# A change to a kernel

A Trainium2 kernel in raw Bass. Each change is traced through the code before it is run; then its result is given, and at the end why.

## The inputs

The reference program's inputs, by name, type and shape:

~~~text
L0_attn_x: float32 [16, 256, 128]
L0_attn_Wq: float32 [128, 128]
L0_attn_Wk: float32 [128, 128]
L0_attn_Wv: float32 [128, 128]
L0_attn_Wp: float32 [128, 128]
L0_attn_bp: float32 [128]
L0_attn_conv_w: float32 [128, 3]
L0_attn_conv_b: float32 [128]
L0_ffn_router_w: float32 [128, 8]
L0_ffn_router_b: float32 [8]
L0_ffn_gate_w: float32 [8, 128, 344]
L0_ffn_up_w: float32 [8, 128, 344]
L0_ffn_down_w: float32 [8, 344, 128]
L0_ffn_sh_gate_w: float32 [128, 344]
L0_ffn_sh_up_w: float32 [128, 344]
L0_ffn_sh_down_w: float32 [344, 128]
~~~

## The kernel

This version passes the check below. Parts that the changes do not touch are left out, as marked.

~~~python
from contextlib import ExitStack
import numpy as np
import concourse.bass as bass
from concourse import mybir
F32 = mybir.dt.float32
F32R = mybir.dt.float32r
I32 = mybir.dt.int32
ALU = mybir.AluOpType
ACT = mybir.ActivationFunctionType
AX = mybir.AxisListType
P = 128
BY_ACT = [0, 1, 4, 5]
NORM_VAR = [3, 11]
class Turn:
    def __init__(self, n, k, r, least):
        self.n, self.k, self.r, self.least = n, k, r, least
    def past(self, depth):
        if isinstance(self.n, int):
            return self.n >= depth
        assert self.least >= depth
        return True
def pipeline(eng, total, lag, ring, step, after={}, loop=True, peeled=1, first=0):
    def at(s, r, k, least):
        def turn(d):
            if isinstance(s, int):
                n = s - d
                return Turn(n, n % ring, n // ring, n) if 0 <= n < total else None
            return Turn(s - d, (k - d) % ring, r + (k - d) // ring, least - d)
        return turn
    def alone(steps):
        for s in steps:
            step(at(s, 0, s % ring, s))
            if s in after:
                after[s]()
    alone(range(first, peeled * ring if loop else total))
    if loop:
        with eng.Fori(peeled, total // ring) as r:
            for k in range(ring):
                step(at(r * ring + k, r, k, peeled * ring + k))
        if total - 1 in after:
            after[total - 1]()
    alone(range(total, total + lag))
def first_turn(d=0):
    return Turn(0, 0, 0, 0) if d == 0 else None
class Chain:
    def __init__(self, eng, sem, start=0, hold=None):
        self.eng, self.sem, self.n, self.hold = eng, sem, start, hold
    def link(self, ins):
        self.n = self.n + 1
        ins.then_inc(self.sem, 1)
        self.eng.wait_ge(self.sem, self.n)
        if self.hold is not None:
            self.eng.sem_inc(self.hold, 1)
def build(nc, x, wqT, wkvT, wpT, bp, conv_w, conv_b, router_w, router_b,
          gate_w, up_w, down_w, sh_gate_w, sh_up_w, sh_down_w, out, slots, pair_out):
    B, S, D = x.shape
    NT = B * S // P
    G = 4
    NG = NT // G
    GT = G * P
    BG = GT // S
    TB = S // P
    HEADS = 16
    HD = D // HEADS
    E, _, F = gate_w.shape
    FC = [P, P, F - 2 * P]
    NC = len(FC)
    TILES = NT * 2 + E
    REC = D + 4
    LOW, ROW, HIGH = slice(0, 2 + D), slice(2, 2 + D), slice(2, REC)
    GU = 2 * F
    WCOLS = 2 * GU + NC * 2 * P
    TOK = NT * P
    EPS = 1e-5
    assert D == P and len(FC) == 3 and 0 < FC[2] <= P and TILES % 8 == 0
    with ExitStack() as ctx:
        def sb(name, shape, dt=F32):
            return ctx.enter_context(nc.sbuf_tensor(name, shape, dt))
        def sem(name):
            return ctx.enter_context(nc.semaphore(name))
        acc = sb("acc", [P, NT, D])
        rec = sb("rec", [P, NT, REC])
        xT = sb("xT", [P, NT * P])
        W = sb("W", [P, E + 1, WCOLS], F32R)
# ... lines 85 to 91 left out
        before = sb("before", [P, P])
# ... lines 93 to 106 left out
        tile_ends = sb("tile_ends", [P, 2, TILES])
        tile_expert = sb("tile_expert", [P, TILES], I32)
        slot_lo = sb("slot_lo", [P, NT], I32)
        slot_hi = sb("slot_hi", [P, NT], I32)
        tile_no = sb("tile_no", [P, TILES])
        mv = sb("mv", [P, NT, 2])
        small = sb("small", [P, 14, NT])
        cols = sb("cols", [P, 6, E])
        counts_i = sb("counts_i", [P, 2, E], I32)
        dest = sb("dest", [P, 8], I32)
        wslot = sb("wslot", [P, 8])
        meta = sb("meta", [P, 4, 4])
        def area(base):
# ... lines 120 to 141 left out
        L = take(NT, E)
# ... lines 143 to 149 left out
        first = take(NT, E)
        pos = first
# ... lines 152 to 154 left out
        silu_s = take(NC, GT)
        h_s = take(NC, GT)
        y_s = take(G, D)
        FP = NC * P
# ... lines 159 to 164 left out
        xh_s = take(2, GT)
        xl_s = take(2, GT)
        hh_s = take(2 * NC, GT)
        hl_s = take(2 * NC, GT)
# ... lines 169 to 175 left out
        def w_down(e):
            return W[:, e, 2 * GU:WCOLS].rearrange("p (c w) -> p c w", c=NC)
        PS = ctx.enter_context(nc.psum_tensor("PS", [P, 8, 512], F32))
        y_psum = PS[:, 6:8, :].rearrange("p b (t w) -> p (b t) w", w=2 * P)
# ... lines 180 to 190 left out
        w_split = sem("w_split")
# ... lines 192 to 206 left out
        tiles_ready = sem("tiles_ready")
# ... lines 208 to 228 left out
        proj_added = sem("proj_added")
        sh_xh = sem("sh_xh")
        sh_xl = sem("sh_xl")
        sh_gu_mm = sem("sh_gu_mm")
        sh_silu = sem("sh_silu")
        sh_h = sem("sh_h")
        sh_hh = sem("sh_hh")
        sh_hl = sem("sh_hl")
        sh_y_mm = sem("sh_y_mm")
        sh_y_act = sem("sh_y_act")
        sh_step = sem("sh_step")
        sh_added = sem("sh_added")
        h_clear = sem("h_clear")
# ... lines 242 to 248 left out
        ex_hT_mm = sem("ex_hT_mm")
# ... lines 250 to 268 left out
        N_CONST = 8
        CLEARS = 9
        @block.sync
        def _(sp):
            for g in range(NG):
                sp.dma_start(acc[:, G * g:G * g + G, :], x_rows[:, G * g:G * g + G, :]).then_inc(x_in[g], 16)
            for dst, src in ((router_sb, router_w), (wq_sb, wqT), (wkv_sb, wkvT), (wp_sb, wpT), (cw, conv_w)):
                sp.dma_start(dst[:, :], src).then_inc(consts_in, 16)
            sp.dma_start(cb[:, :], conv_b.unsqueeze(1)).then_inc(consts_in, 16)
            sp.dma_start(rbias[:, :], router_b.partition_broadcast(P)).then_inc(consts_in, 16)
            sp.dma_start(bpb[:, :], bp.partition_broadcast(P)).then_inc(consts_in, 16)
            def load_weights(gate, up, down, k):
                sp.dma_start(stage[:, k, 0:F], gate).then_inc(stage_in[k], 16)
                sp.dma_start(stage[:, k, F:GU], up).then_inc(stage_in[k], 16)
                d = stage[:, k, GU:].rearrange("p (c w) -> p c w", c=NC)
                sp.dma_start(d[:, 0:2, :], down[0:2 * P, :].rearrange("(c p) w -> p c w", p=P)).then_inc(stage_in[k], 16)
                sp.dma_start(d[0:FC[2], 2, :], down[2 * P:F, :]).then_inc(stage_in[k], 16)
            sp.wait_ge(stage_clear, 1)
            load_weights(sh_gate_w, sh_up_w, sh_down_w, 0)
            load_weights(gate_w[0], up_w[0], down_w[0], 1)
            sp.wait_ge(pad_ready, 1)
            def clear_slots(i):
                n = TILES // CLEARS
                sp.dma_start(slot_rows[:, i * n:(i + 1) * n, :],
                             pad[:, :].unsqueeze(1).to_broadcast([P, n, REC])).then_inc(slots_cleared, 16)
            EARLY = CLEARS - (E - 2)
            for i in range(EARLY):
                clear_slots(i)
            for e in range(1, E):
                sp.wait_ge(w_split, e)
                load_weights(gate_w[e], up_w[e], down_w[e], (e + 1) % 2)
                if e >= 2:
                    clear_slots(EARLY + e - 2)
            sp.wait_ge(w_split, E + 1)
            sp.wait_ge(spread, 16 * 2 * NT)
            def xs_load(turn):
                t = turn(0)
                if t.past(2):
                    sp.wait_ge(ex_xT_mm, 4 * t.n - 4)
                    sp.sem_inc(sp_loads, 1)
                    sp.wait_ge(meta_ready, t.n - 1)
                    sp.sem_inc(sp_loads, 1)
                sp.dma_start(xs[:, 4 * t.k:4 * t.k + 4, :],
                             slot_rows[:, bass.ds(t.n * 4, 4), :]).then_inc(xs_in[t.k], 16)
            pipeline(sp, TILES // 4, 0, 2, xs_load)
            for j in range(4):
                sp.wait_ge(y_sent[j], 16 * TILES // 4)
            pair = pair_out.rearrange("(t p) d -> p t d", p=P)
            Q = NT // 4
            for j in range(4):
                sp.dma_start(xT[:, j * Q * P:(j + 1) * Q * P].rearrange("p (t d) -> p t d", d=D),
                             pair[:, j * Q:(j + 1) * Q, :]).then_inc(pair_in[j], 16)
                sp.dma_start(rec[:, j * Q:(j + 1) * Q, ROW],
                             pair[:, NT + j * Q:NT + (j + 1) * Q, :]).then_inc(pair_in[j], 16)
            for j in range(4):
                sp.wait_ge(fin_ready, j + 1)
                sp.dma_start(out_rows[:, j * Q:(j + 1) * Q, :], acc[:, j * Q:(j + 1) * Q, :]).then_inc(stored, 16)
            sp.wait_ge(stored, 64)
        @block.gpsimd
        def _(pool):
# ... lines 329 to 406 left out
            def send_step(turn):
# ... lines 408 to 411 left out
                for j in range(4):
                    if ahead and j == 2:
                        slot_data(ahead)
                    if t:
# ... lines 416 to 418 left out
                        pool.indirect_dma_start(out=pair_out,
                                                out_offset=bass.IndirectOffsetOnAxis(ap=dest[:, k:k + 1], axis=0),
                                                in_=y_buf[:, j, :], in_offset=None).then_inc(y_sent[j], 16)
            pipeline(pool, TILES // 4, 1, 2, send_step)
        @block.tensor
        def _(pe):
# ... lines 425 to 446 left out
            def products(out_ap, left, right):
# ... lines 448 to 450 left out
                return nc.tensor.matmul(out_ap, ll, rh, start=False, stop=True)
            def shared_gate_up(t, chunks):
                pe.wait_ge(sh_xl, t.n + 1)
                for c in chunks:
                    if t.past(1):
                        pe.wait_ge(sh_h, (t.n - 1) * NC + c + 1)
                    for which in range(2):
                        a = which * F + c * P
                        m = products(PS[0:FC[c], NC * which + c, :],
                                     (W[:, E, a:a + FC[c]], W[:, E, GU + a:GU + a + FC[c]]),
                                     (xh_s[:, t.k, :], xl_s[:, t.k, :]))
                    m.then_inc(sh_gu_mm, 1)
            def shared_begins():
                pe.wait_ge(w_split, 1)
                pe.wait_ge(kvm_ready, NG)
                shared_gate_up(first_turn(0), (0,))
            def attention_step(turn):
                if t := turn(0):
                    pe.wait_ge(xr_in[t.k], 16 * (t.r + 1))
                    if t.past(1):
                        pe.wait_ge(q_ready, t.n)
                    nc.tensor.matmul(PS[:, 0, :], wq_sb[:, :], xr[:, t.k, :], start=True, stop=True).then_inc(q_mm, 1)
                if t := turn(1):
                    pe.wait_ge(k_ready, t.n + 1)
                    pe.wait_ge(v_act, t.n + 1)
                    if t.past(1):
                        pe.wait_ge(kvm_ready, t.n)
                    for j in range(G):
                        b, i = j // TB, j % TB
                        m = nc.tensor.matmul(PS[:, 3, b * (D + 1):(b + 1) * (D + 1)], kb[:, t.k * G + j, :],
                                             vb[:, t.k * G + j, :], start=(i == 0), stop=(i == TB - 1))
                    m.then_inc(state_mm, 1)
                if t := turn(0):
                    for j in range(G):
                        m = nc.tensor.matmul(PS[:, 1 + j // 2, (j % 2) * 2 * D:(j % 2 + 1) * 2 * D],
                                             xr[:, t.k, j * P:(j + 1) * P], wkv_sb[:, :], start=True, stop=True)
                    m.then_inc(kv_mm, 1)
                if t := turn(2):
                    pe.wait_ge(attn_ready, t.n + 1)
                    if t.past(1):
                        pe.wait_ge(at_ready, t.n)
                    for j in range(G):
                        m = nc.tensor.transpose(PS[:, 6, j * P:(j + 1) * P], attn[:, j, :], ident[:, :])
                    m.then_inc(atT_mm, 1)
                    if isinstance(t.n, int) and t.n == NG - 1:
                        shared_gate_up(first_turn(0), range(1, NC))
                if t := turn(1):
                    pe.wait_ge(kvm_ready, t.n + 1)
                    pe.wait_ge(q_ready, t.n + 1)
                    if t.past(1):
                        pe.wait_ge(attn_ready, t.n)
                    for j in range(G):
                        w = D + HEADS
                        m = nc.tensor.matmul(PS[:, 4 + j // 2, (j % 2) * w:(j % 2 + 1) * w],
                                             qT[:, t.k, j * P:(j + 1) * P], kvm[:, t.k * BG + j // TB, :],
                                             start=True, stop=True)
                    m.then_inc(num_mm, 1)
                if t := turn(2):
                    pe.wait_ge(at_ready, t.n + 1)
                    if t.past(1):
                        pe.wait_ge(proj_added, t.n)
                    for j in range(G):
                        m = nc.tensor.matmul(PS[:, 7, j * D:(j + 1) * D], atT[:, t.k, j * P:(j + 1) * P], wp_sb[:, :],
                                             start=True, stop=True)
                    m.then_inc(proj_mm, 1)
            pipeline(pe, NG, 2, 2, attention_step, peeled=2,
                     after={0: count_tokens, 1: lambda: pe.wait_ge(counts_read, 1),
                            NG: shared_begins})
            def shared_step(turn):
                if t := turn(1):
                    shared_gate_up(t, range(NC))
                if y := turn(2):
                    pe.wait_ge(sh_hl, y.n * NC + NC)
                    if y.past(1):
                        pe.wait_ge(sh_added, y.n)
                    for j in range(G):
                        m = down(PS[:, 6 + j // 2, (j % 2) * 2 * P:(j % 2 + 1) * 2 * P], w_down(E),
                                 lambda c, h, j=j: (hh_s, hl_s)[h][0:FC[c], y.k * NC + c, j * P:(j + 1) * P])
                    m.then_inc(sh_y_mm, 1)
            def down(out_ap, wd, hidden):
                for c in range(NC):
                    nc.tensor.matmul(out_ap, hidden(c, 0), wd[0:FC[c], c, :], start=(c == 0), stop=False)
                    m = nc.tensor.matmul(out_ap[:, 0:D], hidden(c, 1), wd[0:FC[c], c, 0:P],
                                         start=False, stop=(c == NC - 1))
                return m
            def experts_of(first):
                return list(nc.values_load_multi_w_load_instructions(
                    tile_expert[0:1, bass.ds(first, 4)], engines=(mybir.EngineType.PE,), min_val=0, max_val=E - 1,
                    skip_runtime_bounds_check_because="a count of seven comparisons")[1])
            known = {}
            def expert_step(turn):
                if t := turn(1):
                    if t.k == 7:
                        known.update(enumerate(experts_of(t.n - 3), 4))
                    if t.k % 4 == 0:
                        known.update(enumerate(experts_of(t.n), t.k))
                if t := turn(0):
                    pe.wait_ge(xs_in[t.k // 4], 16 * (t.r + 1))
                    if t.past(1):
                        pe.wait_ge(ex_xl, t.n)
                    else:
                        pe.wait_ge(sh_h, NG * NC)
                    nc.tensor.transpose(PS[:, 4, 0:P], xs[:, t.k, ROW],
                                        ident[:, :]).then_inc(ex_xT_mm, 1)
                if t := turn(1):
                    w = W[:, bass.ds(known[t.k], 1), 0:2 * GU].rearrange("p e w -> p (e w)")
                    pe.wait_ge(ex_xl, t.n + 1)
                    if t.past(2):
                        pe.wait_ge(ex_h, t.n - 1)
                    p = t.k % 2
                    g, u = PS[:, p, 0:F], PS[:, 2 + p, 0:F]
                    nc.tensor.matmul(g, xh_e[:, p, :], w[:, 0:F], start=True, stop=False)
                    nc.tensor.matmul(g, xh_e[:, p, :], w[:, GU:GU + F], start=False, stop=False)
                    nc.tensor.matmul(u, xh_e[:, p, :], w[:, F:GU], start=True, stop=False)
                    nc.tensor.matmul(u, xh_e[:, p, :], w[:, GU + F:2 * GU], start=False, stop=False)
                    nc.tensor.matmul(g, xl_e[:, p, :], w[:, 0:F], start=False, stop=True)
                    nc.tensor.matmul(u, xl_e[:, p, :], w[:, F:GU], start=False, stop=True).then_inc(ex_gu_mm, 1)
                if t := turn(2):
                    pe.wait_ge(ex_h, t.n + 1)
                    if t.past(2):
                        pe.wait_ge(ex_hl, t.n - 1)
                    p = t.k % 2
                    for c in range(NC):
                        m = nc.tensor.transpose(PS[:, 6 + p, c * P:(c + 1) * P], h_e[:, p, c * P:(c + 1) * P], ident[:, :])
                    m.then_inc(ex_hT_mm, 1)
                if t := turn(3):
                    wd = W[:, bass.ds(known[t.k], 1), 2 * GU:WCOLS].rearrange("p e (c w) -> p (e c) w", c=NC)
                    pe.wait_ge(ex_hl, t.n + 1)
                    if t.past(1):
                        pe.wait_ge(ex_y, t.n)
                    p = t.k % 2
                    down(PS[:, 5, 0:2 * P], wd,
                         lambda c, h, p=p: (hh_e, hl_e)[h][0:FC[c], p, c * P:(c + 1) * P]).then_inc(ex_y_mm, 1)
            pipeline(pe, NG, 2, 2, shared_step, peeled=2, first=2,
                     after={NG: lambda: expert_step(first_turn)})
            pe.wait_ge(tiles_ready, 1)
            pe.wait_ge(w_split, E + 1)
            pe.wait_ge(h_clear, 1)
            pipeline(pe, TILES, 3, 8, expert_step, first=1)
        @block.scalar
        def _(act):
            def high_parts(turns):
                for n in turns:
                    act.wait_ge(stage_in[n % 2], 64 * (n // 2 + 1))
                    e = (n - 1) % (E + 1)
                    nc.scalar.copy(W[:, e, 0:GU], stage[:, n % 2, 0:GU])
                    nc.scalar.copy(w_down(e)[:, :, 0:P],
                                   stage[:, n % 2, GU:].rearrange("p (c w) -> p c w", c=NC)).then_inc(w_high_act, 1)
            def root(h):
                half = slice(h * NT // 2, (h + 1) * NT // 2)
                act.wait_ge(ln_step, NORM_VAR[h])
                nc.scalar.activation(small[:, 1, half], small[:, 0, half], ACT.Sqrt).then_inc(std_ready, 1)
            def norm_step(turn):
                t = turn(0)
                act.wait_ge(xT_mm, t.n + 1)
                nc.scalar.copy(xT[:, t.n * GT:(t.n + 1) * GT], PS[:, t.k, :]).then_inc(xT_out, 1)
            root(0)
            pipeline(act, NG, 0, 2, norm_step, loop=False,
# ... lines 609 to 613 left out
            def second_exponentials():
                act.wait_ge(shifted, 2)
                nc.scalar.activation(small[:, 5, :], small[:, 5, :], ACT.Exp).then_inc(exp_ready, 1)
                high_parts(BY_ACT[3:])
            def attention_step(turn):
                if t := turn(0):
                    act.dma_start(xr[:, t.k, :], xT[:, bass.ds(t.n * GT, GT)]).then_inc(xr_in[t.k], 16)
                if t := turn(1):
                    act.wait_ge(q_mm, t.n + 1)
                    if t.past(2):
                        act.wait_ge(num_mm, t.n - 1)
                    nc.scalar.activation(qT[:, t.k, :], PS[:, 0, :], ACT.Relu, scale=-1.0).then_inc(act_step, 1)
                    act.wait_ge(act_step, 2 * t.n + 1)
                    nc.scalar.activation(qT[:, t.k, :], qT[:, t.k, :], ACT.Exp, scale=-1.0).then_inc(q_act, 1)
                    act.wait_ge(kv_mm, t.n + 1)
                    if t.past(2):
                        act.wait_ge(state_mm, t.n - 1)
                    kk = kb[:, t.k * G:(t.k + 1) * G, :]
                    nc.scalar.activation(kk, kv_psum[:, :, 0:D], ACT.Relu, scale=-1.0).then_inc(act_step, 1)
                    nc.scalar.copy(vb[:, t.k * G:(t.k + 1) * G, 0:D], kv_psum[:, :, D:2 * D]).then_inc(v_act, 1)
                    act.wait_ge(act_step, 2 * t.n + 2)
                    nc.scalar.activation(kk, kk, ACT.Exp, scale=-1.0).then_inc(k_act, 1)
                if t := turn(1):
                    if t.past(2):
                        act.wait_ge(at_ready, t.n - 1)
                        act.sem_inc(act_holds, 1)
                    nc.scalar.activation(loc[:, t.k, :], xT[:, bass.ds(t.n * GT, GT)], ACT.Identity,
                                         bias=cb[:, 0:1], scale=cw[:, 1:2]).then_inc(loc_act, 1)
            act.wait_ge(xT_out, NG)
            pipeline(act, NG, 1, 2, attention_step, peeled=2,
                     after={0: first_exponentials, 1: second_exponentials})
            def shared_step(turn):
                if t := turn(3):
                    act.wait_ge(sh_y_mm, t.n + 1)
                    if t.past(1):
                        act.wait_ge(sh_added, t.n)
                    nc.scalar.copy(y_s, y_psum[:, :, P:2 * P]).then_inc(sh_y_act, 1)
                gu = turn(1)
                for c in range(NC + 1):
                    if gu and c < NC:
                        act.wait_ge(sh_gu_mm, gu.n * NC + c + 1)
                        if gu.past(1):
                            act.wait_ge(sh_h, (gu.n - 1) * NC + c + 1)
                        nc.scalar.activation(silu_s[0:FC[c], c, :], PS[0:FC[c], c, :], ACT.Silu).then_inc(sh_silu, 1)
                    if gu and c > 0:
                        act.wait_ge(sh_h, gu.n * NC + c)
                        if gu.past(2):
                            act.wait_ge(sh_y_mm, gu.n - 1)
                        f = FC[c - 1]
                        nc.scalar.copy(hh_s[0:f, gu.k * NC + c - 1, :], h_s[0:f, c - 1, :]).then_inc(sh_hh, 1)
                    if c == 0 and (t := turn(0)):
                        if t.past(2):
                            act.wait_ge(sh_gu_mm, NC * (t.n - 1))
                        nc.scalar.copy(xh_s[:, t.k, :], xT[:, bass.ds(t.n * GT, GT)]).then_inc(sh_xh, 1)
            def expert_step(turn):
                if t := turn(0):
                    act.wait_ge(ex_xT_mm, t.n + 1)
                    if t.past(2):
                        act.wait_ge(ex_gu_mm, t.n - 1)
                    p = t.k % 2
                    nc.scalar.copy(xh_e[:, p, :], PS[:, 4, 0:P]).then_inc(ex_xh, 1)
                if t := turn(1):
                    p = t.k % 2
                    act.wait_ge(ex_gu_mm, t.n + 1)
                    if t.past(2):
                        act.wait_ge(ex_h, t.n - 1)
                    nc.scalar.activation(silu_e[:, p, :], PS[:, p, 0:F], ACT.Silu).then_inc(ex_silu, 1)
                if t := turn(2):
                    p = t.k % 2
                    act.wait_ge(ex_hT_mm, t.n + 1)
                    if t.past(2):
                        act.wait_ge(ex_y_mm, t.n - 1)
                    nc.scalar.copy(hh_e[:, p, :], PS[:, 6 + p, 0:FP]).then_inc(ex_hh, 1)
                if t := turn(3):
                    p = t.k % 2
                    act.wait_ge(ex_y_mm, t.n + 1)
                    act.wait_ge(meta_ready, 2 * t.r + t.k // 4 + 1)
                    if t.past(2):
                        act.wait_ge(ex_y, t.n - 1)
                    nc.scalar.activation(y_half[:, p, :], PS[:, 5, P:2 * P], ACT.Copy,
                                         scale=wslot[:, t.k:t.k + 1]).then_inc(ex_y_act, 1)
            shared_step(first_turn)
            act.wait_ge(num_mm, NG)
            pipeline(act, NG, 3, 2, shared_step, peeled=2, first=1,
                     after={NG: lambda: expert_step(first_turn)})
            pipeline(act, TILES, 3, 8, expert_step, first=1)
        @block.vector
        def _(dve):
            V = nc.vector
            c = Chain(dve, ln_step)
            for h in range(2):
                half = slice(h * NT // 2, (h + 1) * NT // 2)
# ... lines 706 to 726 left out
                        m.then_inc(xn_ready, 1)
            c = Chain(dve, rt_step)
            def by_token(v):
                return v.unsqueeze(2).to_broadcast([P, NT, E])
            def by_expert(v):
                return v.unsqueeze(1).to_broadcast([P, NT, E])
            (m1, i1, m2, i2, ssum, e2, p1, p2, t1, t2, w1, w2, hi, lo) = (small[:, i, :] for i in range(14))
            dve.wait_ge(masks_ready, 1)
            dve.wait_ge(consts_in, 16 * N_CONST)
            dve.wait_ge(logits_mm, NG)
            c.link(V.tensor_tensor(L, PS[:, 4, 0:NT * E].rearrange("p (t e) -> p t e", e=E), by_expert(rbias[:, :]), ALU.add))
            c.link(V.tensor_reduce(m1, L, AX.X, ALU.max))
            V.tensor_tensor(ex, L, by_token(m1), ALU.subtract).then_inc(shifted, 1)
            def largest(values, m, i, mask):
                c.link(V.tensor_tensor(tmp, values, by_token(m), ALU.is_equal))
# ... lines 742 to 746 left out
            c.link(V.tensor_reduce(m2, L2, AX.X, ALU.max))
            V.tensor_tensor(e2, m2, m1, ALU.subtract).then_inc(shifted, 1)
            largest(L2, m2, i2, second)
            V.tensor_tensor(chosen, first, second, ALU.add).then_inc(chosen_ready, 1)
            n_tiles, ends, base = cols[:, 0, :], cols[:, 1, :], cols[:, 2, :]
            def experts_tiles():
                dve.wait_ge(exp_ready, 1)
                V.tensor_reduce(ssum, ex, AX.X, ALU.add)
                dve.wait_ge(counts_mm, 1)
                V.tensor_copy(totals, PS[:, 6, NT * E:2 * NT * E].rearrange("p (t e) -> p e t", e=E))
                V.tensor_copy(pos, PS[:, 6, 0:NT * E].rearrange("p (t e) -> p t e", e=E)).then_inc(counts_read, 1)
                dve.wait_ge(counts_read, 1)
                flat = "p e t -> p (e t)"
# ... lines 760 to 765 left out
                c.link(V.tensor_tensor_scan(ends, ones[:, 0:E], n_tiles, 0.0, ALU.mult, ALU.add))
            def pairs_slots():
                c.link(V.tensor_tensor(base, ends, n_tiles, ALU.subtract))
                c.link(V.tensor_scalar(base, base, float(P), None, ALU.mult))
                c.link(V.tensor_tensor(upto, upto, totals, ALU.subtract))
                c.link(V.tensor_tensor(upto, upto, base.unsqueeze(2).to_broadcast([P, E, NT]), ALU.add))
                c.link(V.tensor_tensor(pos, pos, upto.rearrange("p e t -> p t e"), ALU.add))
                c.link(V.tensor_tensor(pos, pos, chosen, ALU.mult))
                dve.wait_ge(bias_added, 1)
            def lower_and_higher():
                c.link(V.tensor_reduce(hi, pos, AX.X, ALU.max))
                c.link(V.tensor_reduce(lo, pos, AX.X, ALU.add))
                c.link(V.tensor_tensor(lo, lo, hi, ALU.subtract))
                V.tensor_scalar(slot_hi[:, :], hi, float(REC // 2), 1.0, ALU.mult, ALU.add)
                V.tensor_scalar(slot_lo[:, :], lo, float(REC // 2), None, ALU.mult)
                dve.wait_ge(exp_ready, 2)
                c.link(V.reciprocal(p1, ssum))
                c.link(V.tensor_tensor(p2, e2, p1, ALU.mult))
            def weights():
                c.link(V.scalar_tensor_tensor(t1, p1, 1e-20, p2, ALU.add, ALU.add))
                c.link(V.reciprocal(t2, t1))
                c.link(V.tensor_tensor(w1, p1, t2, ALU.mult))
                c.link(V.tensor_tensor(w2, p2, t2, ALU.mult))
                c.link(V.tensor_tensor(t1, i1, i2, ALU.is_lt))
                c.link(V.tensor_tensor(t2, i1, i2, ALU.is_gt))
                c.link(V.tensor_tensor(p1, w1, t1, ALU.mult))
                c.link(V.tensor_tensor(p2, w2, t2, ALU.mult))
                c.link(V.tensor_tensor(rec[:, :, 1], p1, p2, ALU.add))
                c.link(V.tensor_tensor(p1, w1, t2, ALU.mult))
                c.link(V.tensor_tensor(p2, w2, t1, ALU.mult))
                V.tensor_tensor(rec[:, :, REC - 1], p1, p2, ALU.add).then_inc(routed, 1)
            num_psum = [PS[:, 4 + b, 0:2 * (D + HEADS)].rearrange("p (t w) -> p t w", t=2) for b in range(2)]
            seq = "p (b s) -> p b s"
            def attention_step(turn):
                if t := turn(1):
                    dve.wait_ge(state_mm, t.n + 1)
                    if t.past(2):
                        dve.wait_ge(num_mm, t.n - 1)
                    st = PS[:, 3, 0:BG * (D + 1)].rearrange("p (b w) -> p b w", b=BG)
                    km = kvm[:, t.k * BG:(t.k + 1) * BG, :]
                    V.tensor_tensor(km[:, :, 0:D], st[:, :, 0:D], head_block[:, :, :].rearrange("p h d -> p (h d)")
                                    .unsqueeze(1).to_broadcast([P, BG, D]), ALU.mult)
                    V.tensor_tensor(km[:, :, D:D + HEADS], st[:, :, D:D + 1].to_broadcast([P, BG, HEADS]),
                                    head_rows[:, :].unsqueeze(1).to_broadcast([P, BG, HEADS]), ALU.mult).then_inc(kvm_ready, 1)
                if t := turn(0):
                    dve.wait_ge(q_act, t.n + 1)
                    V.scalar_tensor_tensor(qT[:, t.k, :], PS[:, 0, :], 0.0, qT[:, t.k, :],
                                           ALU.max, ALU.add).then_inc(q_ready, 1)
                if t := turn(2):
                    dve.wait_ge(atT_mm, t.n + 1)
                    dve.wait_ge(loc_ready, t.n + 1)
                    if t.past(2):
                        dve.wait_ge(proj_mm, t.n - 1)
                    V.tensor_tensor(atT[:, t.k, :], PS[:, 6, :], loc[:, t.k, :], ALU.add).then_inc(at_ready, 1)
                if t := turn(0):
                    dve.wait_ge(k_act, t.n + 1)
                    kk = kb[:, t.k * G:(t.k + 1) * G, :]
                    V.scalar_tensor_tensor(kk, kv_psum[:, :, 0:D], 0.0, kk, ALU.max, ALU.add).then_inc(k_ready, 1)
                if t := turn(1):
                    dve.wait_ge(num_mm, t.n + 1)
                    for b in range(2):
                        m = V.tensor_scalar(den[:, 2 * b:2 * b + 2, :], num_psum[b][:, :, D:D + HEADS], 1e-6, None, ALU.max)
                    m.then_inc(num_step, 1)
                    l3 = loc[:, t.k, :].rearrange(seq, s=S)
                    x3 = xT[:, bass.ds(t.n * GT, GT)].rearrange(seq, s=S)
                    dve.wait_ge(loc_act, t.n + 1)
                    V.scalar_tensor_tensor(l3[:, :, 1:S], x3[:, :, 0:S - 1], cw[:, 0:1], l3[:, :, 1:S],
                                           ALU.mult, ALU.add).then_inc(conv_step, 1)
                    dve.wait_ge(num_step, 2 * t.n + 1)
                    V.reciprocal(rden, den).then_inc(num_step, 1)
                    dve.wait_ge(conv_step, t.n + 1)
                    V.scalar_tensor_tensor(l3[:, :, 0:S - 1], x3[:, :, 1:S], cw[:, 2:3], l3[:, :, 0:S - 1],
                                           ALU.mult, ALU.add).then_inc(loc_ready, 1)
                    dve.wait_ge(num_step, 2 * t.n + 2)
                    if t.past(1):
                        dve.wait_ge(atT_mm, t.n)
                    for b in range(2):
                        m = V.tensor_tensor(attn[:, 2 * b:2 * b + 2, :].rearrange("p t (h d) -> p t h d", d=HD),
                                            num_psum[b][:, :, 0:D].rearrange("p t (h d) -> p t h d", d=HD),
                                            rden[:, 2 * b:2 * b + 2, :].unsqueeze(3).to_broadcast([P, 2, HEADS, HD]),
                                            ALU.mult)
                    m.then_inc(attn_ready, 1)
                if t := turn(2):
                    dve.wait_ge(proj_mm, t.n + 1)
                    a = acc[:, bass.ds(t.n * G, G), :].rearrange("p t d -> p (t d)")
                    V.tensor_tensor(a, PS[:, 7, :], a, ALU.add).then_inc(proj_added, 1)
            def shared_step(turn):
                if t := turn(3):
                    dve.wait_ge(sh_y_act, t.n + 1)
                    a = acc[:, bass.ds(t.n * G, G), :]
                    V.tensor_tensor(a, y_psum[:, :, 0:P], a, ALU.add).then_inc(sh_step, 1)
                    dve.wait_ge(sh_step, t.n + 1)
                    V.tensor_tensor(a, a, y_s, ALU.add).then_inc(sh_added, 1)
                gu = turn(1)
                for c in range(NC + 1):
                    if gu and c < NC:
                        f, m = FC[c], gu.n * NC + c
                        dve.wait_ge(sh_silu, m + 1)
                        if gu.past(1):
                            dve.wait_ge(sh_hl, m - NC + 1)
                        V.tensor_tensor(h_s[0:f, c, :], PS[0:f, NC + c, :], silu_s[0:f, c, :], ALU.mult).then_inc(sh_h, 1)
                    if gu and c > 0:
                        f, c1 = FC[c - 1], c - 1
                        dve.wait_ge(sh_hh, gu.n * NC + c)
                        V.tensor_tensor(hl_s[0:f, gu.k * NC + c1, :], h_s[0:f, c1, :],
                                        hh_s[0:f, gu.k * NC + c1, :].bitcast(F32), ALU.subtract).then_inc(sh_hl, 1)
                    if c == 0 and (t := turn(0)):
                        dve.wait_ge(sh_xh, t.n + 1)
                        V.tensor_tensor(xl_s[:, t.k, :], xT[:, bass.ds(t.n * GT, GT)], xh_s[:, t.k, :].bitcast(F32),
                                        ALU.subtract).then_inc(sh_xl, 1)
            pipeline(dve, NG, 2, 2, attention_step, peeled=2,
                     after={0: experts_tiles, 1: pairs_slots, 2: lower_and_higher, 3: weights,
                            NG - 1: lambda: shared_step(first_turn)})
            V.memset(h_e[:, :, F:FP], 0.0).then_inc(h_clear, 1)
            def expert_step(turn):
                if t := turn(0):
                    dve.wait_ge(ex_xh, t.n + 1)
                    p = t.k % 2
                    V.tensor_tensor(xl_e[:, p, :], PS[:, 4, 0:P], xh_e[:, p, :].bitcast(F32),
                                    ALU.subtract).then_inc(ex_xl, 1)
                if t := turn(1):
                    p = t.k % 2
                    dve.wait_ge(ex_silu, t.n + 1)
                    if t.past(2):
                        dve.wait_ge(ex_hT_mm, t.n - 1)
                    V.tensor_tensor(h_e[:, p, 0:F], PS[:, 2 + p, 0:F], silu_e[:, p, :], ALU.mult).then_inc(ex_h, 1)
                if t := turn(2):
                    p = t.k % 2
                    dve.wait_ge(ex_hh, t.n + 1)
                    V.tensor_tensor(hl_e[:, p, :], PS[:, 6 + p, 0:FP], hh_e[:, p, :].bitcast(F32),
                                    ALU.subtract).then_inc(ex_hl, 1)
                if t := turn(3):
                    p = t.k % 2
                    dve.wait_ge(ex_y_act, t.n + 1)
                    if t.past(4):
                        dve.wait_ge(y_sent[t.k % 4], 16 * (2 * t.r + t.k // 4))
                    V.scalar_tensor_tensor(y_buf[:, t.k % 4, :], PS[:, 5, 0:P],
                                           wslot[:, t.k:t.k + 1], y_half[:, p, :], ALU.mult, ALU.add).then_inc(ex_y, 1)
            pipeline(dve, NG, 3, 2, shared_step, peeled=2, first=1,
                     after={NG: lambda: expert_step(first_turn)})
            pipeline(dve, TILES, 3, 8, expert_step, first=1)
            Q = NT // 4
            for j in range(4):
                dve.wait_ge(pair_in[j], 32)
                a = acc[:, j * Q:(j + 1) * Q, :]
                V.tensor_tensor(a, a, xT[:, j * Q * P:(j + 1) * Q * P].rearrange("p (t d) -> p t d", d=D),
                                ALU.add).then_inc(fin_step, 1)
                dve.wait_ge(fin_step, j + 1)
                V.tensor_tensor(a, a, rec[:, j * Q:(j + 1) * Q, ROW], ALU.add).then_inc(fin_ready, 1)
_SHAPES = [("L0_attn_bp", None), ("L0_attn_conv_w", None), ("L0_attn_conv_b", None), ("L0_ffn_router_w", None),
           ("L0_ffn_router_b", None), ("L0_ffn_gate_w", None), ("L0_ffn_up_w", None), ("L0_ffn_down_w", None),
           ("L0_ffn_sh_gate_w", None), ("L0_ffn_sh_up_w", None), ("L0_ffn_sh_down_w", None)]
def kernel(**inputs):
# ... lines 919 to 922 left out
    def dram(name, a):
        a = np.ascontiguousarray(a)
        arrays[name] = a
        return nc.dram_tensor(name, a.shape, mybir.dt.from_np(a.dtype), kind="ExternalInput").ap()
# ... lines 927 to 931 left out
    out = nc.dram_tensor("out", x.shape, F32, kind="ExternalOutput").ap()
    tokens, d = x.shape[0] * x.shape[1], x.shape[2]
    n_slots = (2 * tokens // P + inputs["L0_ffn_gate_w"].shape[0]) * P
    slots = nc.dram_tensor("slots", (n_slots, d + 4), F32, kind="Internal").ap()
    pair_out = nc.dram_tensor("pair_out", (2 * tokens + n_slots, d), F32, kind="Internal").ap()
# ... lines 937 to 940 left out
~~~

## The check

Each version is built for the chip and then run in the instruction-level simulator with its race detector on. The run must end, and the outputs must be finite and agree with the reference within bounds. A version can fail by a data race, a semaphore race, a deadlock, NaN or inf, wrong values, a read of memory that it has not written, or a refusal by the build. The simulator fills memory that was never written with NaN and refuses most reads of bytes that still belong to an earlier tile.

## Change 1, to the kernel above

~~~diff
--- before.py
+++ after.py
@@ -40,8 +40,12 @@
         if total - 1 in after:
             after[total - 1]()
     alone(range(total, total + lag))
-def first_turn(d=0):
-    return Turn(0, 0, 0, 0) if d == 0 else None
+def item(n, ring):
+    return Turn(n, n % ring, n // ring, n)
+def single(n, d, ring):
+    return lambda at: item(n, ring) if at == d else None
+def known(t, n):
+    return isinstance(t.n, int) and t.n == n
 class Chain:
     def __init__(self, eng, sem, start=0, hold=None):
         self.eng, self.sem, self.n, self.hold = eng, sem, start, hold
@@ -110,7 +114,7 @@
         slot_hi = sb("slot_hi", [P, NT], I32)
         tile_no = sb("tile_no", [P, TILES])
         mv = sb("mv", [P, NT, 2])
-        small = sb("small", [P, 14, NT])
+        small = sb("small", [P, 16, NT])
         cols = sb("cols", [P, 6, E])
         counts_i = sb("counts_i", [P, 2, E], I32)
         dest = sb("dest", [P, 8], I32)
@@ -463,7 +467,7 @@
             def shared_begins():
                 pe.wait_ge(w_split, 1)
                 pe.wait_ge(kvm_ready, NG)
-                shared_gate_up(first_turn(0), (0,))
+                shared_gate_up(item(0, 2), (0,))
             def attention_step(turn):
                 if t := turn(0):
                     pe.wait_ge(xr_in[t.k], 16 * (t.r + 1))
@@ -492,8 +496,8 @@
                     for j in range(G):
                         m = nc.tensor.transpose(PS[:, 6, j * P:(j + 1) * P], attn[:, j, :], ident[:, :])
                     m.then_inc(atT_mm, 1)
-                    if isinstance(t.n, int) and t.n == NG - 1:
-                        shared_gate_up(first_turn(0), range(1, NC))
+                    if known(t, NG - 1):
+                        shared_gate_up(item(0, 2), range(1, NC))
                 if t := turn(1):
                     pe.wait_ge(kvm_ready, t.n + 1)
                     pe.wait_ge(q_ready, t.n + 1)
@@ -523,6 +527,8 @@
                     pe.wait_ge(sh_hl, y.n * NC + NC)
                     if y.past(1):
                         pe.wait_ge(sh_added, y.n)
+                    else:
+                        pe.wait_ge(proj_added, NG)
                     for j in range(G):
                         m = down(PS[:, 6 + j // 2, (j % 2) * 2 * P:(j % 2 + 1) * 2 * P], w_down(E),
                                  lambda c, h, j=j: (hh_s, hl_s)[h][0:FC[c], y.k * NC + c, j * P:(j + 1) * P])
@@ -537,23 +543,21 @@
                 return list(nc.values_load_multi_w_load_instructions(
                     tile_expert[0:1, bass.ds(first, 4)], engines=(mybir.EngineType.PE,), min_val=0, max_val=E - 1,
                     skip_runtime_bounds_check_because="a count of seven comparisons")[1])
-            known = {}
+            experts = {}
             def expert_step(turn):
                 if t := turn(1):
                     if t.k == 7:
-                        known.update(enumerate(experts_of(t.n - 3), 4))
+                        experts.update(enumerate(experts_of(t.n - 3), 4))
                     if t.k % 4 == 0:
-                        known.update(enumerate(experts_of(t.n), t.k))
+                        experts.update(enumerate(experts_of(t.n), t.k))
                 if t := turn(0):
                     pe.wait_ge(xs_in[t.k // 4], 16 * (t.r + 1))
                     if t.past(1):
                         pe.wait_ge(ex_xl, t.n)
-                    else:
-                        pe.wait_ge(sh_h, NG * NC)
                     nc.tensor.transpose(PS[:, 4, 0:P], xs[:, t.k, ROW],
                                         ident[:, :]).then_inc(ex_xT_mm, 1)
                 if t := turn(1):
-                    w = W[:, bass.ds(known[t.k], 1), 0:2 * GU].rearrange("p e w -> p (e w)")
+                    w = W[:, bass.ds(experts[t.k], 1), 0:2 * GU].rearrange("p e w -> p (e w)")
                     pe.wait_ge(ex_xl, t.n + 1)
                     if t.past(2):
                         pe.wait_ge(ex_h, t.n - 1)
@@ -574,19 +578,22 @@
                         m = nc.tensor.transpose(PS[:, 6 + p, c * P:(c + 1) * P], h_e[:, p, c * P:(c + 1) * P], ident[:, :])
                     m.then_inc(ex_hT_mm, 1)
                 if t := turn(3):
-                    wd = W[:, bass.ds(known[t.k], 1), 2 * GU:WCOLS].rearrange("p e (c w) -> p (e c) w", c=NC)
+                    wd = W[:, bass.ds(experts[t.k], 1), 2 * GU:WCOLS].rearrange("p e (c w) -> p (e c) w", c=NC)
                     pe.wait_ge(ex_hl, t.n + 1)
                     if t.past(1):
                         pe.wait_ge(ex_y, t.n)
                     p = t.k % 2
                     down(PS[:, 5, 0:2 * P], wd,
                          lambda c, h, p=p: (hh_e, hl_e)[h][0:FC[c], p, c * P:(c + 1) * P]).then_inc(ex_y_mm, 1)
-            pipeline(pe, NG, 2, 2, shared_step, peeled=2, first=2,
-                     after={NG: lambda: expert_step(first_turn)})
-            pe.wait_ge(tiles_ready, 1)
-            pe.wait_ge(w_split, E + 1)
-            pe.wait_ge(h_clear, 1)
-            pipeline(pe, TILES, 3, 8, expert_step, first=1)
+            def experts_begin():
+                pe.wait_ge(sh_h, NG * NC)
+                pe.wait_ge(tiles_ready, 1)
+                pe.wait_ge(w_split, E + 1)
+                pe.wait_ge(h_clear, 1)
+                expert_step(single(0, 0, 8))
+                expert_step(lambda d: item(1 - d, 8) if d < 2 else None)
+            pipeline(pe, NG, 2, 2, shared_step, peeled=2, first=2, after={NG: experts_begin})
+            pipeline(pe, TILES, 3, 8, expert_step, first=2)
         @block.scalar
         def _(act):
             def high_parts(turns):
@@ -642,6 +649,10 @@
             act.wait_ge(xT_out, NG)
             pipeline(act, NG, 1, 2, attention_step, peeled=2,
                      after={0: first_exponentials, 1: second_exponentials})
+            def shared_high(t):
+                if t.past(2):
+                    act.wait_ge(sh_gu_mm, NC * (t.n - 1))
+                nc.scalar.copy(xh_s[:, t.k, :], xT[:, bass.ds(t.n * GT, GT)]).then_inc(sh_xh, 1)
             def shared_step(turn):
                 if t := turn(3):
                     act.wait_ge(sh_y_mm, t.n + 1)
@@ -661,10 +672,8 @@
                             act.wait_ge(sh_y_mm, gu.n - 1)
                         f = FC[c - 1]
                         nc.scalar.copy(hh_s[0:f, gu.k * NC + c - 1, :], h_s[0:f, c - 1, :]).then_inc(sh_hh, 1)
-                    if c == 0 and (t := turn(0)):
-                        if t.past(2):
-                            act.wait_ge(sh_gu_mm, NC * (t.n - 1))
-                        nc.scalar.copy(xh_s[:, t.k, :], xT[:, bass.ds(t.n * GT, GT)]).then_inc(sh_xh, 1)
+                    if c == 0 and (t := turn(0)) and t.past(2):
+                        shared_high(t)
             def expert_step(turn):
                 if t := turn(0):
                     act.wait_ge(ex_xT_mm, t.n + 1)
@@ -692,11 +701,13 @@
                         act.wait_ge(ex_y, t.n - 1)
                     nc.scalar.activation(y_half[:, p, :], PS[:, 5, P:2 * P], ACT.Copy,
                                          scale=wslot[:, t.k:t.k + 1]).then_inc(ex_y_act, 1)
-            shared_step(first_turn)
+            for n in range(2):
+                shared_high(item(n, 2))
             act.wait_ge(num_mm, NG)
             pipeline(act, NG, 3, 2, shared_step, peeled=2, first=1,
-                     after={NG: lambda: expert_step(first_turn)})
-            pipeline(act, TILES, 3, 8, expert_step, first=1)
+                     after={NG: lambda: expert_step(single(0, 0, 8)),
+                            NG + 1: lambda: expert_step(lambda d: item(1 - d, 8) if d < 2 else None)})
+            pipeline(act, TILES, 3, 8, expert_step, first=2)
         @block.vector
         def _(dve):
             V = nc.vector
@@ -730,7 +741,8 @@
                 return v.unsqueeze(2).to_broadcast([P, NT, E])
             def by_expert(v):
                 return v.unsqueeze(1).to_broadcast([P, NT, E])
-            (m1, i1, m2, i2, ssum, e2, p1, p2, t1, t2, w1, w2, hi, lo) = (small[:, i, :] for i in range(14))
+            (m1, i1, m2, i2, ssum, e2, p1, p2, t1, t2, w1, w2, hi, lo, first_low, second_low) = (
+                small[:, i, :] for i in range(16))
             dve.wait_ge(masks_ready, 1)
             dve.wait_ge(consts_in, 16 * N_CONST)
             dve.wait_ge(logits_mm, NG)
@@ -773,7 +785,7 @@
                 c.link(V.tensor_tensor(pos, pos, chosen, ALU.mult))
                 dve.wait_ge(bias_added, 1)
             def lower_and_higher():
-                c.link(V.tensor_reduce(hi, pos, AX.X, ALU.max))
+                V.tensor_reduce(hi, pos, AX.X, ALU.max)
                 c.link(V.tensor_reduce(lo, pos, AX.X, ALU.add))
                 c.link(V.tensor_tensor(lo, lo, hi, ALU.subtract))
                 V.tensor_scalar(slot_hi[:, :], hi, float(REC // 2), 1.0, ALU.mult, ALU.add)
@@ -784,18 +796,44 @@
             def weights():
                 c.link(V.scalar_tensor_tensor(t1, p1, 1e-20, p2, ALU.add, ALU.add))
                 c.link(V.reciprocal(t2, t1))
-                c.link(V.tensor_tensor(w1, p1, t2, ALU.mult))
-                c.link(V.tensor_tensor(w2, p2, t2, ALU.mult))
-                c.link(V.tensor_tensor(t1, i1, i2, ALU.is_lt))
-                c.link(V.tensor_tensor(t2, i1, i2, ALU.is_gt))
-                c.link(V.tensor_tensor(p1, w1, t1, ALU.mult))
-                c.link(V.tensor_tensor(p2, w2, t2, ALU.mult))
-                c.link(V.tensor_tensor(rec[:, :, 1], p1, p2, ALU.add))
-                c.link(V.tensor_tensor(p1, w1, t2, ALU.mult))
-                c.link(V.tensor_tensor(p2, w2, t1, ALU.mult))
+                V.tensor_tensor(w1, p1, t2, ALU.mult)
+                V.tensor_tensor(w2, p2, t2, ALU.mult)
+                V.tensor_tensor(first_low, i1, i2, ALU.is_lt)
+                c.link(V.tensor_tensor(second_low, i1, i2, ALU.is_gt))
+                V.tensor_tensor(m1, w1, first_low, ALU.mult)
+                V.tensor_tensor(m2, w2, second_low, ALU.mult)
+                V.tensor_tensor(p1, w1, second_low, ALU.mult)
+                c.link(V.tensor_tensor(p2, w2, first_low, ALU.mult))
+                V.tensor_tensor(rec[:, :, 1], m1, m2, ALU.add)
                 V.tensor_tensor(rec[:, :, REC - 1], p1, p2, ALU.add).then_inc(routed, 1)
             num_psum = [PS[:, 4 + b, 0:2 * (D + HEADS)].rearrange("p (t w) -> p t w", t=2) for b in range(2)]
             seq = "p (b s) -> p b s"
+            def shared_low(t):
+                dve.wait_ge(sh_xh, t.n + 1)
+                V.tensor_tensor(xl_s[:, t.k, :], xT[:, bass.ds(t.n * GT, GT)], xh_s[:, t.k, :].bitcast(F32),
+                                ALU.subtract).then_inc(sh_xl, 1)
+            def shared_step(turn):
+                if t := turn(3):
+                    dve.wait_ge(sh_y_act, t.n + 1)
+                    a = acc[:, bass.ds(t.n * G, G), :]
+                    V.tensor_tensor(a, y_psum[:, :, 0:P], a, ALU.add).then_inc(sh_step, 1)
+                    dve.wait_ge(sh_step, t.n + 1)
+                    V.tensor_tensor(a, a, y_s, ALU.add).then_inc(sh_added, 1)
+                gu = turn(1)
+                for c in range(NC + 1):
+                    if gu and c < NC:
+                        f, m = FC[c], gu.n * NC + c
+                        dve.wait_ge(sh_silu, m + 1)
+                        if gu.past(1):
+                            dve.wait_ge(sh_hl, m - NC + 1)
+                        V.tensor_tensor(h_s[0:f, c, :], PS[0:f, NC + c, :], silu_s[0:f, c, :], ALU.mult).then_inc(sh_h, 1)
+                    if gu and c > 0:
+                        f, c1 = FC[c - 1], c - 1
+                        dve.wait_ge(sh_hh, gu.n * NC + c)
+                        V.tensor_tensor(hl_s[0:f, gu.k * NC + c1, :], h_s[0:f, c1, :],
+                                        hh_s[0:f, gu.k * NC + c1, :].bitcast(F32), ALU.subtract).then_inc(sh_hl, 1)
+                    if c == 0 and (t := turn(0)) and t.past(2):
+                        shared_low(t)
             def attention_step(turn):
                 if t := turn(1):
                     dve.wait_ge(state_mm, t.n + 1)
@@ -817,6 +855,9 @@
                     if t.past(2):
                         dve.wait_ge(proj_mm, t.n - 1)
                     V.tensor_tensor(atT[:, t.k, :], PS[:, 6, :], loc[:, t.k, :], ALU.add).then_inc(at_ready, 1)
+                    for n in range(2):
+                        if known(t, NG - 2 + n):
+                            shared_low(item(n, 2))
                 if t := turn(0):
                     dve.wait_ge(k_act, t.n + 1)
                     kk = kb[:, t.k * G:(t.k + 1) * G, :]
@@ -846,36 +887,13 @@
                                             ALU.mult)
                     m.then_inc(attn_ready, 1)
                 if t := turn(2):
+                    if known(t, NG - 1):
+                        shared_step(single(0, 1, 2))
                     dve.wait_ge(proj_mm, t.n + 1)
                     a = acc[:, bass.ds(t.n * G, G), :].rearrange("p t d -> p (t d)")
                     V.tensor_tensor(a, PS[:, 7, :], a, ALU.add).then_inc(proj_added, 1)
-            def shared_step(turn):
-                if t := turn(3):
-                    dve.wait_ge(sh_y_act, t.n + 1)
-                    a = acc[:, bass.ds(t.n * G, G), :]
-                    V.tensor_tensor(a, y_psum[:, :, 0:P], a, ALU.add).then_inc(sh_step, 1)
-                    dve.wait_ge(sh_step, t.n + 1)
-                    V.tensor_tensor(a, a, y_s, ALU.add).then_inc(sh_added, 1)
-                gu = turn(1)
-                for c in range(NC + 1):
-                    if gu and c < NC:
-                        f, m = FC[c], gu.n * NC + c
-                        dve.wait_ge(sh_silu, m + 1)
-                        if gu.past(1):
-                            dve.wait_ge(sh_hl, m - NC + 1)
-                        V.tensor_tensor(h_s[0:f, c, :], PS[0:f, NC + c, :], silu_s[0:f, c, :], ALU.mult).then_inc(sh_h, 1)
-                    if gu and c > 0:
-                        f, c1 = FC[c - 1], c - 1
-                        dve.wait_ge(sh_hh, gu.n * NC + c)
-                        V.tensor_tensor(hl_s[0:f, gu.k * NC + c1, :], h_s[0:f, c1, :],
-                                        hh_s[0:f, gu.k * NC + c1, :].bitcast(F32), ALU.subtract).then_inc(sh_hl, 1)
-                    if c == 0 and (t := turn(0)):
-                        dve.wait_ge(sh_xh, t.n + 1)
-                        V.tensor_tensor(xl_s[:, t.k, :], xT[:, bass.ds(t.n * GT, GT)], xh_s[:, t.k, :].bitcast(F32),
-                                        ALU.subtract).then_inc(sh_xl, 1)
             pipeline(dve, NG, 2, 2, attention_step, peeled=2,
-                     after={0: experts_tiles, 1: pairs_slots, 2: lower_and_higher, 3: weights,
-                            NG - 1: lambda: shared_step(first_turn)})
+                     after={0: experts_tiles, 1: pairs_slots, 2: lower_and_higher, 3: weights})
             V.memset(h_e[:, :, F:FP], 0.0).then_inc(h_clear, 1)
             def expert_step(turn):
                 if t := turn(0):
@@ -901,9 +919,10 @@
                         dve.wait_ge(y_sent[t.k % 4], 16 * (2 * t.r + t.k // 4))
                     V.scalar_tensor_tensor(y_buf[:, t.k % 4, :], PS[:, 5, 0:P],
                                            wslot[:, t.k:t.k + 1], y_half[:, p, :], ALU.mult, ALU.add).then_inc(ex_y, 1)
-            pipeline(dve, NG, 3, 2, shared_step, peeled=2, first=1,
-                     after={NG: lambda: expert_step(first_turn)})
-            pipeline(dve, TILES, 3, 8, expert_step, first=1)
+            pipeline(dve, NG, 3, 2, shared_step, peeled=2, first=2,
+                     after={NG: lambda: expert_step(single(0, 0, 8)),
+                            NG + 1: lambda: expert_step(lambda d: item(1 - d, 8) if d < 2 else None)})
+            pipeline(dve, TILES, 3, 8, expert_step, first=2)
             Q = NT // 4
             for j in range(4):
                 dve.wait_ge(pair_in[j], 32)
~~~

### Trace

1. Hunks in order.
- Helpers `item`, `single`, `known` replace `first_turn`.
- `small` grows to 16 rows (`first_low`, `second_low`).
- PE attention: `item(0, 2)` replaces `first_turn(0)`.
- PE `shared_step`: new wait `proj_added >= NG` before down 0 (banks 6, 7).
- PE dict `known` becomes `experts`. The `sh_h` wait moves to `experts_begin`, which also issues expert step 1 after shared step NG (banks 4, 0, 2).
- ACT: `shared_high` for items 0 and 1 is issued before `num_mm >= NG`. Expert step 1 follows shared step NG+1.
- DVE: links dropped in `lower_and_higher` and `weights`; `m1`, `m2` reused.
- DVE: `shared_low` 0 and 1, and the gate/up stage of item 0, move into the attention tail. The shared pipeline starts at 2.
- DVE: expert step 1 follows shared step NG+1.

2. Helpers and space. `item(0, 2)` is `Turn(0,0,0,0)`, as before. The dict rename leaves `known` as the global function. In the loop `t.n` is symbolic, so `known` is False. Attention step NG-1 lies in the loop, with `turn(2)` = NG-3. The tail steps NG and NG+1 give integer `t.n` of NG-2 and NG-1, so both hooks fire. In shared loops `least` is 4 or more, so `t.past(2)` holds its assert. `small` grows by 8·NT bytes per partition, which is small.

3. DVE links. `hi` is written unlinked, then `c.link(reduce lo)` waits before `lo - hi`. DVE's queue is strict FIFO by the Trainium skill's PSUM page, and the increment sits on the later instruction. In `weights`, `w1`, `w2`, `first_low` precede the link on `second_low`; `m1`, `m2`, `p1` precede the link on `p2`. Every read follows a link. The earlier readers of `p1` (`w1 = p1*t2`) and of `m1`, `m2` lie before links. `first_low` and `second_low` are written before their first read. `rec[:, :, 1]` precedes the instruction carrying `routed`. These close.

4. Early `xh_s[:, 1]`. ACT now writes slot 1 before `act.wait_ge(num_mm, NG)`; that write used to follow it, in shared step 1. Slot 0 was always written before that wait. `xh_s` comes from `take`, and `area`/`take` are left out, so an overlap of slot 1 with attention buffers cannot be read off. It stays open as a risk.

5. Attention tail, deadlock question. ACT finishes attention step NG (item NG-1), which needs `q_mm`, `kv_mm` at NG, `num_mm`/`state_mm` at NG-2 and `at_ready` at NG-2, all from step NG-1 or earlier elsewhere. It then raises `sh_xh` to 2 with no wait. DVE step NG: `at_ready` = NG-1, then `shared_low(0)` waits `sh_xh >= 1`, raises `sh_xl` to 1. PE `shared_begins` needs `sh_xl >= 1` and `kvm_ready >= NG` (start of DVE step NG): met. DVE step NG+1: `atT_mm >= NG`, `at_ready` = NG, `shared_low(1)`, `sh_xl` = 2. Then the item 0 stage waits `sh_silu` 1..3. PE issues chunks 1, 2 right after `atT_mm` in step NG+1, with only `sh_xl >= 1`. ACT step 1 raises `sh_silu` and `sh_hh` in alternation with `sh_h`, `sh_hl`. PE's last projection needs `at_ready` NG and `proj_added` NG-1, both raised before that stage. No cycle appears.

6. Down 0 on banks 6, 7. `proj_added` = NG now comes after `sh_hl` = 3 on DVE, so `sh_hl` no longer covers the read of `PS[:, 7, :]`. The new `pe.wait_ge(proj_added, NG)` covers it. PE step 2 first issues gate/up of item 1 (`sh_xl >= 2`, `sh_h` 1..3, banks 0-5), all supplied. Counts: ACT step 1 skips `shared_high` (n=1 fails `past(2)`), step 2 does n=2 with `sh_gu_mm >= 3`. `sh_xh`, `sh_xl` still end at NG; DVE step 2 handles item 1. Early `h_s`, `hl_s` writes remain behind `sh_silu`.

7. Expert start on PE. After shared step NG (gate/up NG-1, down NG-2), `experts_begin` waits `sh_h >= 3·NG`, so the last reads of banks 0-5 are done. It transposes tile 0 into bank 4, loads experts 0-3 after `tiles_ready`, waits `ex_xl >= 1` and `xs_in[0] >= 16`, transposes tile 1, then runs gate/up of tile 0 into banks 0, 2. `ex_xl` = 1 comes from DVE's hook after step NG, needing `ex_xh` from ACT's hook after step NG, needing `ex_xT_mm` 1. ACT step NG needs `sh_y_mm` NG-2 and `sh_gu_mm` 3·NG, both issued. None of this needs down NG-1, which PE issues in step NG+1 with `sh_added >= NG-1`.

8. Does `sh_added` = NG-1 arrive? It is item NG-2, `turn(3)` of DVE step NG+1, needing `sh_y_act` NG-1 from ACT step NG+1, needing `sh_y_mm` NG-1 (down NG-2, issued). It arrives. Both hooks after NG+1 then need `ex_xT_mm` 2 and `ex_gu_mm` 1, already issued; `ex_xh` 2, `ex_xl` 2, `ex_silu` 1, `ex_h` 1 follow. Step NG+2 needs `sh_y_mm` = NG from PE step NG+1. No cycle. `ex_h` of tile 0 writes `h_e[:, 0, 0:F]` and ACT writes `silu_e` earlier than before, while `hh_s`/`hl_s` of item NG-1 and `y_s` are live; their placement is in the left-out lines.

9. Banks 6, 7 at the handover. Expert step 2 on PE, `turn(2)` with t.n = 0:
`pe.wait_ge(ex_h, t.n + 1)`, `past(2)` false, then `nc.tensor.transpose(PS[:, 6 + p, c * P:(c + 1) * P], ...)` into bank 6, columns 0:384. Down NG-1 just wrote banks 6, 7. Its readers are in step NG+2: ACT `nc.scalar.copy(y_s, y_psum[:, :, P:2 * P])` and DVE `V.tensor_tensor(a, y_psum[:, :, 0:P], a, ALU.add)`. Is the transpose ordered after them? In the passing version `ex_h` = 1 was raised in DVE's expert pipeline, after all of shared step NG+2, which itself waits `sh_y_act`; that gave the order. Now `ex_h` = 1 is raised in the hook after step NG+1, before step NG+2 on DVE. PE's other waits in expert step 2 are `ex_xl >= 2` (same hook), `xs_in[0] >= 16`; none is raised after step NG+2. No wait on `sh_added >= NG` or `sh_y_act >= NG` exists in PE's expert code. The transpose therefore overwrites bank 6 with nothing ordering it against the two reads of item NG-1's result.

10. Tile 1's transpose (bank 7) waits `ex_h >= 2`, raised in DVE expert step 2, after step NG+2: ordered. Down of tile 0 into bank 5 follows `sh_h >= 3·NG`. `experts[0]` is loaded in the step-1 lambda; step 2 uses `experts[1]` from the same load.

11. Weighing. No deadlock or count mismatch was found. The missing order in step 9 exists on every schedule: PE writes `PS[:, 6, 0:384]` while ACT and DVE read `y_psum` for item NG-1 with no semaphore path. Wrong values would follow only at the output. The possible overlaps of steps 4 and 8 would also surface as data races. The forecast is a data race on PSUM bank 6.

Verdict before the run: it fails with a data race (chance of passing: 4 in 100).

### Result

The version failed with a data race.

~~~text
PsumBankConflict: PSUM bank conflict (core 0): Activation READ(PS) and the earlier PE WRITE(PS) both use PSUM bank 6, partitions 0-31, and nothing orders them: the earlier instruction is PE instruction #588 and engine Activation is only synchronized with PE instructions through #578.
Prior Instruction I-1436 :  PE Matmult out=[dt.float32@PS_set+3328:[[4096, 128], [1, 128]]] in=[dt.float32@ident_set:[[128, 128], [1, 128]], dt.float32@work_set+4528:[[7368, 128], [1, 128]]] start_tensor_calc=True stop_tensor_calc=True is_transpose=True tile_size=(128, 128) tile_position=(0, 0)  update:S[ex_hT_mm]++1
Current Instruction I-2864 : ACT TensorCopy wait:S[sh_added]>=7 out=[dt.float32@work_set+3072:[[7368, 128], [1, 512]]] in=[dt.float32@PS_set+3200:[[4096, 128], [256, 4], [1, 128]]]  update:S[sh_y_act]++1
~~~

## Trying a fix

Step 9 found this fault: PE #588 is tile 0's transpose into bank 6 (`ex_hT_mm`), and the Activation `y_s` copy, waiting `sh_added` >= 7, still reads item NG-1 there. The transpose has to wait for `sh_added` = NG, which covers both readers.

~~~diff
--- before.py
+++ after.py
@@ -574,4 +574,6 @@
                     if t.past(2):
                         pe.wait_ge(ex_hl, t.n - 1)
+                    else:
+                        pe.wait_ge(sh_added, NG)
                     p = t.k % 2
                     for c in range(NC):
~~~

`sh_added` = NG follows the DVE read and, through `sh_y_act`, the ACT read. It needs the last down and the hooks' `ex_xT_mm` 2 and `ex_gu_mm` 1, all issued by PE before the new wait, so no cycle forms. Tile 1 repeats the wait harmlessly and no count changes. Reuse of left-out buffer space later in the expert phase is the remaining risk, and a small one. Chance of passing: 90 in 100.

The patched version passed the check.

The pass confirms that `sh_added` = NG orders both reads before the transposes; the patched version was not run on a chip. The patch cures the fault and keeps the early expert steps. Tile 0's transposes can no longer overlap those reads, and tile 1's wait adds nothing. The wait could also stand before the last `pipeline(pe, TILES, ...)`, but would then hold tile 2's transpose and tile 1's gate/up too. The forecast's words on left-out buffer space are a guess.

## Why change 1 failed

The rule is on the Trainium skill's PSUM page: two engines on one bank and quadrant need a semaphore between them. Before the change `ex_h` = 1, raised by DVE after its shared step NG+2, was that semaphore for bank 6.

A chip can be harmed, depending on timing (not run): accesses that overlap in time raise `PSUM_COLLISION`, and transposes that land before the reads overwrite columns 0:384, of which ACT needs 128:256 and DVE needs 0:128 and 256:384.

The trace in hindsight. Step 9 decided it and holds. The message names only ACT's read; DVE's unordered read, also in step 9, is closed by the same wait.

Steps 4 and 8 left `xh_s`, `h_e` and `silu_e` overlaps open because `take` and `area` are left out. The patched version keeps those early writes and the simulator reports no race on them. Step 3 took DVE's queue order as completion order for the unlinked instructions; the patched version keeps them too, which settles nothing about the chip.

To carry over. When the first steps of a pipeline are moved into the tail of the previous one, list the PSUM banks and shared buffers that the moved steps and the steps after them use, above all where `past(...)` is false and a wait is skipped. For each, check that every conflicting access of the previous phase, on the same engine too (except between this kernel's PE matmuls and transposes), is ordered before the new one, for instance by a wait on that step or by an earlier wait on the same engine.
